# A change to a kernel

A Trainium2 kernel in raw Bass. Each change is traced through the code before it is run; then its result is given, and at the end why.

## The inputs

From the reference program:

~~~python
kernel_name = 'mk_prb_d2_jaxref_r8_e4f409'
~~~

The reference program's inputs, by name, type and shape:

~~~text
L0_attn_x: float32 [16, 512, 128]
L0_attn_Wq: float32 [128, 128]
L0_attn_Wk: float32 [128, 128]
L0_attn_Wv: float32 [128, 128]
L0_attn_Wo: float32 [128, 128]
L0_attn_W_down_kv: float32 [128, 32]
L0_attn_W_up_k: float32 [32, 128]
L0_attn_W_up_v: float32 [32, 128]
L0_ffn_g1: float32 [128]
L0_ffn_w_qkv: float32 [128, 384]
L0_ffn_w_o: float32 [128, 128]
L0_ffn_g2: float32 [128]
L0_ffn_w_router: float32 [128, 8]
L0_ffn_w1: float32 [8, 128, 256]
L0_ffn_w2: float32 [8, 256, 128]
L1_attn_w_qkv: float32 [128, 3072]
L1_attn_w_out: float32 [1024, 128]
L1_attn_ln_g: float32 [128]
L1_attn_ln_b: float32 [128]
L1_attn_mem_beta: float32 [1, 16, 1, 1]
L1_ffn_weight: float32 [128, 128]
L1_ffn_bias: float32 [128]
~~~

## The kernel

This version passes the check below. Parts that the changes do not touch are left out, as marked.

~~~python
from contextlib import ExitStack
import numpy as np
import concourse.bass as bass
from concourse import mybir
F32 = mybir.dt.float32
BF16 = mybir.dt.bfloat16
I32 = mybir.dt.int32
U32 = mybir.dt.uint32
ALU = mybir.AluOpType
ACT = mybir.ActivationFunctionType
AX = mybir.AxisListType
P = 128
# ... lines 13 to 27 left out
def clear(nc, sems):
    nums = sorted(s.num for s in sems)
# ... lines 30 to 34 left out
def fold_weights(nc, c, W):
    with ExitStack() as ctx:
        sb = lambda n, s, d=F32: ctx.enter_context(nc.sbuf_tensor(n, s, d))
        sem = lambda n: ctx.enter_context(nc.semaphore(n))
# ... lines 39 to 94 left out
def front(nc, c, W, nb, K=2):
    with ExitStack() as ctx:
# ... lines 97 to 113 left out
        x_in, stats, factors, normed, v_step, p_step = (sem(n) for n in "x_in stats factors normed v_step p_step".split())
        turned, turned_cp, pa, qa_cp, ka_cp, va_cp = (sem(n) for n in "turned turned_cp pa qa_cp ka_cp va_cp".split())
        pb, roped_ps, roped, vb_cp, squared, normsq, nmax = (sem(n) for n in "pb roped_ps roped vb_cp squared normsq nmax".split())
        part1, rest1, part2, part3, stored, ones_set = (sem(n) for n in "part1 rest1 part2 part3 stored ones_set".split())
# ... lines 118 to 122 left out
        with nc.Fori(0, nb // K) as i:
            clear(nc, sems)
            with nc.Block() as block:
                @block.sync
                def _(sp):
                    for k in range(K):
                        sp.dma_start(x[:, k], c["x"][bass.ds(i * K + k, 1)].rearrange("o (c p) d -> p (o c) d", p=P)).then_inc(x_in, 16)
                    n = 0
                    for k in range(K):
                        sp.wait_ge(normed, k + 1)
                        sp.dma_start(c["xn_d"][bass.ds(i * K + k, 1)].rearrange("o (c p) d -> p (o c) d", p=P), xn[:, k]).then_inc(stored, 16)
                        n += 1
                    for k in range(K):
                        for a in range(2):
                            sp.wait_ge((va_cp, vb_cp)[a], k + 1)
                            sp.dma_start(c["v_d"][bass.ds((i * K + k) * 2 + a, 1)].rearrange("o p f -> p (o f)"),
                                         v[:, k, a].rearrange("p c f -> p (c f)")).then_inc(stored, 16)
                            n += 1
                    for k in range(K):
                        for t in range(4):
                            sp.wait_ge(part3, 4 * k + t + 1)
                            dst = c["parts_d"][bass.ds((i * K + k) * 4 + t, 1)].rearrange("o s p f -> p (o s) f")
                            sp.dma_start(dst[:, 0:3], parts[:, k, t]).then_inc(stored, 16)
                            n += 1
                            if t % 2 == 0:
                                sp.dma_start(dst[:, 3:5], parts[:, k, t, 0:2]).then_inc(stored, 16)
                                n += 1
                    sp.wait_ge(stored, 16 * n)
                @block.gpsimd
                def _(pool):
# ... lines 153 to 168 left out
                    def split(k, t):
                        pool.wait_ge(part1, 4 * k + t + 1)
                        pool.tensor_tensor(res[:, k, t], qk[:, k, t], parts[:, k, t, 0], ALU.subtract).then_inc(rest1, 1)
                        pool.wait_ge(part2, 4 * k + t + 1)
                        pool.tensor_tensor(parts[:, k, t, 2], res[:, k, t], parts[:, k, t, 1], ALU.subtract).then_inc(part3, 1)
                    for k in range(K):
# ... lines 175 to 179 left out
                        split(k, 0)
                        split(k, 1)
# ... lines 182 to 184 left out
                        split(k, 2)
                        split(k, 3)
# ... lines 187 to 248 left out
                def _(dve):
# ... lines 250 to 282 left out
                    for k in range(K):
                        dve.wait_ge(normsq, k + 1)
                        for t in range(2):
                            ins = dve.tensor_reduce(W["nmax"][:, bass.ds(i * (2 * K) + 2 * k + t, 1)], ps[0:H, 4 * k + 2 + t, :], AX.X, ALU.max)
                        ins.then_inc(nmax, 1)
                    dve.wait_ge(nmax, K)
def attend(nc, c, W, nb):
    with ExitStack() as ctx:
# ... lines 291 to 309 left out
        on = sb("on", [P, KB, 2, NC, D])
# ... lines 311 to 314 left out
        v_in, filled, read_v, read_a, exped = (sem(n) for n in "v_in filled read_v read_a exped".split())
        pv, ot_cp, job, job_read, m_ready = (sem(n) for n in "pv ot_cp job job_read m_ready".split())
        m_in = [sem(f"m_in{n}") for n in range(4 * KB)]
        stored, v_step, p_step = (sem(n) for n in "stored v_step p_step".split())
# ... lines 319 to 338 left out
        for G, e in enumerate(groups):
# ... lines 340 to 345 left out
        for n, what in sorted(wishes, key=lambda w: w[0]):
# ... lines 347 to 363 left out
        with nc.Fori(0, nb // KB) as i:
            clear(nc, sems)
            with nc.Block() as block:
                @block.sync
                def _(sp):
                    def operand(dst, bb, t, rot, h0, nh, sem_):
                        src = c["parts_d"][bass.ds((i * KB + bb) * 4 + t, 1)][:, rot:rot + 3]
# ... lines 371 to 402 left out
                    for a in range(2 * KB):
                        sp.dma_start(v[:, a // 2, a % 2].rearrange("p c f -> p (c f)"),
                                     c["v_d"][bass.ds(i * (2 * KB) + a, 1)].rearrange("o p f -> p (o f)")).then_inc(v_in, 16)
# ... lines 406 to 410 left out
                    for _, load, n in sorted(steps, key=lambda w: w[0]):
                        load(n)
                    for bb in range(KB):
                        for a in range(2):
                            last = max(n for n, j in enumerate(jobs) if j[0] == "OT" and j[2][:2] == ("AT"[a], bb))
                            sp.wait_ge(job_read, last + 1)
                            sp.dma_start(c["on_d"][bass.ds((i * KB + bb) * 2 + a, 1)].rearrange("o p f -> p (o f)"),
                                         on[:, bb, a].rearrange("p c f -> p (c f)")).then_inc(stored, 16)
                    sp.wait_ge(stored, 16 * 2 * KB)
# ... lines 420 to 582 left out
def tail(nc, c, W, nb, K=2):
    with ExitStack() as ctx:
# ... lines 585 to 590 left out
        on, onT = sb("on", [P, K, 2, NC, D]), sb("onT", [P, K, 2, S])
# ... lines 592 to 596 left out
        on_t, on_cp, outp, h_sum, x1d, stats, factors, xfd, xft, xfc = (
            sem(n) for n in "on_t on_cp outp h_sum x1d stats factors xfd xft xfc".split())
        hdone, logit, lsub, lexp, probd, stored, v_step, p_step = (sem(n) for n in "hdone logit lsub lexp probd stored v_step p_step".split())
        flat = lambda ap: ap.rearrange("p c d -> p (c d)")
        with nc.Fori(0, nb // K) as i:
            clear(nc, sems)
            with nc.Block() as block:
                @block.sync
                def _(sp):
                    seq = lambda t, k: t[bass.ds(i * K + k, 1)].rearrange("o (c p) d -> p (o c) d", p=P)
                    for k in range(K):
                        for a in range(2):
                            sp.dma_start(flat(on[:, k, a]), c["on_d"][bass.ds((i * K + k) * 2 + a, 1)].rearrange("o p f -> p (o f)")).then_inc(loaded[k], 16)
                        sp.dma_start(x[:, k], seq(c["x"], k)).then_inc(loaded[k], 16)
                        sp.dma_start(xn[:, k], seq(c["xn_d"], k)).then_inc(loaded[k], 16)
                    for k in range(K):
                        sp.wait_ge(x1d, k + 1)
                        sp.dma_start(seq(c["x1_d"], k), x1[:, k]).then_inc(stored, 16)
                        sp.wait_ge(hdone, k + 1)
                        sp.dma_start(seq(c["h_d"], k), hs[:, k]).then_inc(stored, 16)
                    for k in range(K):
                        sp.wait_ge(xfd, k + 1)
                        sp.dma_start(seq(c["xf_d"], k), xf[:, k]).then_inc(stored, 16)
                    for k in range(K):
                        sp.wait_ge(probd, k + 1)
                        sp.dma_start(c["pr_d"][:, bass.ds(i * K + k, 1)].rearrange("p o c e -> p (o c) e"), pr[:, k]).then_inc(stored, 16)
                    sp.wait_ge(stored, 64 * K)
# ... lines 624 to 730 left out
def attend_any(nc, c, W, nb):
    with ExitStack() as ctx:
# ... lines 733 to 746 left out
        on, onT = sb("on", [P, NC, D]), sb("onT", [P, S])
        ps = ctx.enter_context(nc.psum_tensor("an_ps", [P, 8, 512], F32))
        x_in, turned, turned_cp, proj, k_cp, qv_cp, masked = (sem(n) for n in "x_in turned turned_cp proj k_cp qv_cp masked".split())
        scored, clipped, reduced, maxed, exped = (sem(n) for n in "scored clipped reduced maxed exped".split())
        transposed, evacuated, pv, ot_cp, ot_t = (sem(n) for n in "transposed evacuated pv ot_cp ot_t".split())
        zeroed, inverted, weighed, on_t, on_cp, projo, based, added, stored = (
            sem(n) for n in "zeroed inverted weighed on_t on_cp projo based added stored".split())
        S0, TP0, OT, OTT, M0, M1 = 0, 2, 4, 5, 6, 7
        LAST = UNITS + 14
        def wait(eng, s, n):
            if n > 0:
                eng.wait_ge(s, n)
        with nc.Fori(0, nb) as i:
            clear(nc, sems)
            with nc.Block() as block:
                @block.sync
                def _(sp):
                    seq = lambda t: t[bass.ds(i, 1)].rearrange("o (c p) d -> p (o c) d", p=P)
                    for dst, src in ((xn, "xn_d"), (x, "x"), (x1, "x1_d")):
                        sp.dma_start(dst[:], seq(c[src])).then_inc(x_in, 16)
                    sp.wait_ge(added, 1)
                    sp.dma_start(seq(c["h_d"]), hs[:]).then_inc(stored, 16)
                    sp.wait_ge(stored, 16)
# ... lines 770 to 888 left out
def route(nc, c, W, R):
    with ExitStack() as ctx:
        sb = lambda n, s, d=F32: ctx.enter_context(nc.sbuf_tensor("rt_" + n, s, d))
        sem = lambda n: ctx.enter_context(nc.semaphore(n))
# ... lines 893 to 900 left out
        ones, before = sb("ones", [P, P]), sb("before", [P, P])
# ... lines 902 to 910 left out
        pt = sb("pt", [P, 2, 2], BF16)
# ... lines 912 to 934 left out
        def _(dve):
# ... lines 936 to 988 left out
            with dve.Fori(0, NT // 2) as i:
                for b in range(2):
                    dve.wait_ge(placed, i * 2 + 1)
                    dve.tensor_copy(pt[:, b], ptid[:, bass.ds(i * 2 + b, 1)].rearrange("p a b -> p (a b)"))
                    dve.tensor_tensor(onehot[:, b].rearrange("p (e s) -> p e s", e=E), slots[:],
                                      pos[:, :, bass.ds(i * 2 + b, 1)].broadcast_to([P, E, CAP]), ALU.is_equal).then_inc(hot, 1)
# ... lines 995 to 1002 left out
        def _(pe):
# ... lines 1004 to 1011 left out
            with pe.Fori(0, NT // 2) as i:
                for b in range(2):
                    pe.wait_ge(hot, i * 2 + b + 1)
                    for m in range(3):
                        w = min(512, E * CAP - 512 * m)
                        ins = pe.matmul(ps[0:2, 3 + m, 0:w], pt[:, b], onehot[:, b, 512 * m:512 * m + w],
# ... lines 1018 to 1023 left out
def experts(nc, c, W, R):
    with ExitStack() as ctx:
        sb = lambda n, s, d=F32: ctx.enter_context(nc.sbuf_tensor("ex_" + n, s, d))
        sem = lambda n: ctx.enter_context(nc.semaphore(n))
# ... lines 1028 to 1043 left out
        def _(pool):
            for m in range(2 * E):
                pool.indirect_dma_start(xe[0:HALF, m, :], None, c["xf_d"].rearrange("b s d -> (b s) d"),
                                        bass.IndirectOffsetOnAxis(rows[0:HALF, m, 0:1], 0)).then_inc(fetched[m // 2], 16)
                pool.indirect_dma_start(ge[0:HALF, m, :], None, c["gate_d"],
                                        bass.IndirectOffsetOnAxis(rows[0:HALF, m, 1:2], 0)).then_inc(fetched[m // 2], 16)
            for m in range(2 * E):
# ... lines 1051 to 1053 left out
                pool.indirect_dma_start(c["h_d"].rearrange("b s d -> (b s) d"),
                                        bass.IndirectOffsetOnAxis(rows[0:HALF, m, 0:1], 0), ye[0:HALF, m, :], None,
                                        compute_op=ALU.add).then_inc(summed, 16)
            pool.wait_ge(summed, 32 * E)
        @block.tensor
        def _(pe):
            for e in range(E):
                b = e % 2
                pe.wait_ge(fetched[e], 64)
                if e >= 2:
                    pe.wait_ge(turned_cp, e - 1)
                for k in range(2):
                    ins = pe.transpose(ps[:, b, k * HALF:(k + 1) * HALF], xe[0:HALF, 2 * e + k, :], W["ident"][0:HALF, 0:HALF])
                ins.then_inc(turned, 1)
                pe.wait_ge(turned_cp, e + 1)
                pe.wait_ge(s_in, 32)
                if e >= 2:
                    pe.wait_ge(relued, e - 1)
                for f in range(2):
                    ins = pe.matmul(ps[:, 2 + b, f * CAP:(f + 1) * CAP], w1[:, e, f * P:(f + 1) * P], xeT[:, b], start=True, stop=True)
                ins.then_inc(hidden, 1)
                pe.wait_ge(relued, e + 1)
                if e >= 2:
                    pe.wait_ge(scaled, e - 1)
                for k in range(2):
                    for f in range(2):
                        ins = pe.matmul(ps[0:HALF, 4 + b, k * D:(k + 1) * D], hT[:, b, f, k * HALF:(k + 1) * HALF], w2[:, e, f, :],
                                        start=(f == 0), stop=(f == 1))
                ins.then_inc(out, 1)
        @block.scalar
        def _(act):
            for e in range(E):
                b = e % 2
                act.wait_ge(turned, e + 1)
                act.copy(xeT[:, b], ps[:, b, 0:CAP]).then_inc(turned_cp, 1)
                act.wait_ge(hidden, e + 1)
                act.activation(hT[:, b].rearrange("p f s -> p (f s)"), ps[:, 2 + b, 0:2 * CAP], ACT.Relu).then_inc(relued, 1)
        @block.vector
        def _(dve):
            for e in range(E):
                dve.wait_ge(out, e + 1)
                for k in range(2):
                    m = 2 * e + k
                    ins = dve.tensor_scalar(ye[0:HALF, m, :], ps[0:HALF, 4 + e % 2, k * D:(k + 1) * D], ge[0:HALF, m, e:e + 1], None, ALU.mult)
# ... lines 1098 to 1104 stand in the diff
QMAX = 448.0
Q_ROUND = 1.5 * 2.0 ** 20
Q_LEAST = 2.0 ** -6
def quantize(dve, link, dst, src, scale, tmp, mag):
    link(dve.tensor_scalar(tmp, src, scale, None, ALU.mult))
    link(dve.tensor_scalar(mag.bitcast(I32), tmp.bitcast(I32), 0x7F800000, None, ALU.bitwise_and))
    link(dve.tensor_scalar(mag, mag, Q_LEAST, Q_ROUND, ALU.max, ALU.mult))
    link(dve.tensor_tensor(tmp, tmp, mag, ALU.add))
    return dve.tensor_tensor(dst, tmp, mag, ALU.subtract)
def scale_factors(nc, c, V):
    with ExitStack() as ctx:
        sb = lambda n, s, d=F32: ctx.enter_context(nc.sbuf_tensor("sf_" + n, s, d))
        sem = lambda n: ctx.enter_context(nc.semaphore(n))
        NL = 4
        h = sb("h", [P, 2, NT // NL, D])
        st, mv = sb("st", [P, NT // NL, 6]), sb("mv", [P, NT // NL, 2])
        ve, rstd = sb("ve", [P, NT // NL]), sb("rstd", [P, NT // NL])
        half = sb("half", [P, NT // NL])
        lohi, am = sb("lohi", [P, 2, NT // NL]), sb("am", [P, NL, 2])
        top = sb("top", [P, 2])
        row, mrow, srow = sb("row", [2, P]), sb("mrow", [2, 1]), sb("srow", [2, 1])
        dia = sb("dia", [2, 2])
        ones2 = sb("ones2", [2, P])
        w, wT, tmp, mag = sb("w", [P, D]), sb("wT", [P, D]), sb("tmp", [P, D]), sb("mag", [P, D])
        beta = sb("beta", [P, H])
        ps = ctx.enter_context(nc.psum_tensor("sf_ps", [P, 8, 512], F32))
        s_w, s_h = sem("sf_w"), [sem("sf_h0"), sem("sf_h1")]
        step, stat, fact, used = sem("sf_step"), sem("sf_stat"), sem("sf_fact"), sem("sf_used")
        pe_s, act_s, halves = sem("sf_pe"), sem("sf_act"), sem("sf_halves")
        loads = [(V["wqkv"][:], c["w1qkv"]), (V["wout"][:], c["wout"].rearrange("(j p) d -> p j d", p=P)),
                 (V["g"][:], c["ln_g"]), (V["b"][:], c["ln_b"]), (V["bias"][:], c["bias"]), (beta[:], c["beta"]),
                 (V["ident"][:], c["ident"]), (V["cos"][:], c["cos1"]), (V["sin"][:], c["sin1"]), (V["mask"][:], c["mask1"]),
                 (w[:], c["wffn"])]
        block = ctx.enter_context(nc.Block())
        h_all = c["h_d"].rearrange("b (k p) d -> p (b k) d", p=P)
        K = NT // NL
        @block.sync
        def _(sp):
            for n in range(NL):
                if n >= 2:
# ... lines 1145 to 1206 left out
            link(dve.tensor_copy(wT[:], ps[:, 0, 0:D]))
            dve.wait_ge(act_s, 1)
            link(dve.tensor_scalar(V["beta"][:], V["beta"][:], 1.0, None, ALU.add))
            link(dve.reciprocal(V["beta"][:], V["beta"][:]))
            link(dve.tensor_scalar(V["rest"][:], V["beta"][:], -1.0, 1.0, ALU.mult, ALU.add))
            dve.wait_ge(pe_s, 2)
            link(dve.tensor_reduce(mrow[:], ps[0:2, 1, 0:P], AX.X, ALU.max))
            link(dve.tensor_scalar(mrow[:], mrow[:], 1e-12, None, ALU.max))
            link(dve.reciprocal(srow[:], mrow[:]))
            link(dve.tensor_scalar(srow[:], srow[:], QMAX, None, ALU.mult))
            dve.tensor_scalar(dia[:], V["ident"][0:2, 0:2], srow[:, 0:1], None, ALU.mult).then_inc(used, 1)
            dve.wait_ge(pe_s, 3)
            link(dve.tensor_copy(V["qs"][:, 0:2], ps[:, 2, 0:2]))
            link(dve.reciprocal(V["qs"][:, 2:4], V["qs"][:, 0:2]))
            link(dve.tensor_tensor(V["qs"][:, 4:5], V["qs"][:, 2:3], V["qs"][:, 3:4], ALU.mult))
            link(quantize(dve, link, V["wq"][:], wT[:], V["qs"][:, 1:2], tmp[:], mag[:]))
def scan(nc, c, V, out, nseg):
    with ExitStack() as ctx:
        sb = lambda n, s, d=F32: ctx.enter_context(nc.sbuf_tensor("sc_" + n, s, d))
        sems = []
        def sem(n):
            sems.append(ctx.enter_context(nc.semaphore("sc_" + n)))
            return sems[-1]
        ht, xn, xnn = sb("ht", [P, 2, BG, D]), sb("xn", [P, BG, D]), sb("xnn", [P, BG, D])
        y, hb = sb("y", [P, 2, BG, D]), sb("hb", [P, 2, BG, D])
        st, mv, sc = sb("st", [P, BG, 6]), sb("mv", [P, BG, 2]), sb("sc", [P, 4, BG])
        tq, mq, xq = sb("tq", [P, BG, D]), sb("mq", [P, BG, D]), sb("xq", [P, BG, D], BF16)
        xT, xqT = sb("xT", [P, 2, S]), sb("xqT", [P, 2, S], BF16)
        uu = V["uu"]
        sig = [sb("sq", [P, 4, S]), sb("sk", [P, 4, S])]
        skN = sb("skN", [P, 4, BG, P])
        ol = sb("ol", [P, 4, BG, 2, DH])
        ee, relu = sb("ee", [P, 2, S]), sb("relu", [P, 2, S])
        ra, rb = sb("ra", [P, 2, S]), sb("rb", [P, 2, S])
        rot = [sb("qr", [P, 2, S]), sb("kr", [P, 2, S])]
        GH = 2 * BG
        ss, pT = sb("ss", [P, 2, GH, SEG]), sb("pT", [P, 4, GH, SEG])
        mx, sm = sb("mx", [P, GH]), sb("sm", [P, 4, GH])
        rk, rq = sb("rk", [P, GH]), sb("rq", [P, GH])
        t1, t2 = sb("t1", [P, 2, GH, DH]), sb("t2", [P, 2, GH, DH])
        oT = sb("oT", [P, 2, S])
        ps = ctx.enter_context(nc.psum_tensor("sc_ps", [P, 8, 512], F32))
        names = ("h_in0 h_in1 stat fact xn_d xnn_d xq_d step xt xt_c xqt xqt_c hb_d ffn ffn_c vp v_c pj ex mn rp sn sg add_d sS skt skc "
                 "smask sx se pt pvd old kr_s qr_s kd ud qd od up mu ott otc oproj ydone stored").split()
        G = {n: sem(n) for n in names}
        h_seg = c["h_d"].rearrange("(g f) (s i) d -> f s i g d", f=B1, i=SEG)
        o_seg = out.rearrange("(g f) (s i) d -> f s i g d", f=B1, i=SEG)
        def wait(eng, name, n):
            if n > 0:
                eng.wait_ge(G[name], n)
        flat = lambda ap: ap.rearrange("p g d -> p (g d)")
        by_pos = lambda ap: ap.rearrange("p (n i) -> p n i", i=SEG)
        table = lambda name, q: V[name][:, q].unsqueeze(1).broadcast_to([P, S // SEG, SEG])
        def linker(eng):
            count = [0]
            def link(ins):
                count[0] += 1
                ins.then_inc(G["step"], 1)
                eng.wait_ge(G["step"], count[0])
            return link
        def load(sp, seg, j):
            for f in range(B1):
                sp.dma_start(ht[32 * f:32 * f + 32, j % 2], h_seg[f, bass.ds(seg, 1)].rearrange("o i g d -> (o i) g d")).then_inc(G[f"h_in{j % 2}"], 16)
        def wait_h(eng, j):
            wait(eng, f"h_in{j % 2}", 64 * max(1, (j + 1) // 2))
        def moments(dve, link, j, n, k):
            src = (ht[:, j % 2], xn)[k]
            if k == 0:
                wait_h(dve, j)
            else:
                wait(dve, "xn_d", n)
            for g in range(BG):
                ins = dve.bn_stats(st[:, g], src[:, g])
            link(ins)
            for g in range(BG):
                ins = dve.bn_aggr(mv[:, g], st[:, g])
            link(ins)
            dve.tensor_scalar(sc[:, 2 * k], mv[:, :, 1], 1e-5, None, ALU.add).then_inc(G["stat"], 1)
        def root(pool, n, k):
            wait(pool, "stat", 2 * (n - 1) + k + 1)
            pool.tensor_tensor(sc[:, 2 * k + 1], sc[:, 2 * k], V["mhalf"][:, 0:BG], ALU.pow).then_inc(G["fact"], 1)
        def normalize(dve, j, n, k):
            dst, src = (xn, xnn)[k], (ht[:, j % 2], xn)[k]
            wait(dve, "fact", 2 * (n - 1) + k + 1)
            wait(dve, "xt", n - 1)
            for g in range(BG):
                ins = dve.tensor_scalar(dst[:, g], src[:, g], mv[:, g, 0:1], sc[:, 2 * k + 1, g:g + 1], ALU.subtract, ALU.mult)
            ins.then_inc(G[("xn_d", "xnn_d")[k]], 1)
        def add_bias(pool, j):
            wait_h(pool, j)
            pool.tensor_tensor(hb[:, j % 2], ht[:, j % 2], V["bias"][:].unsqueeze(1).broadcast_to([P, BG, D]), ALU.add).then_inc(G["hb_d"], 1)
# ... lines 1298 to 1316 left out
        def prepare(seg):
            with nc.Block() as block:
                @block.sync
                def _(sp):
                    load(sp, seg, 0)
                @block.vector
                def _(dve):
                    link = linker(dve)
                    for k in range(2):
                        moments(dve, link, 0, 1, k)
                        normalize(dve, 0, 1, k)
                    round_fp8(dve, link, 1)
                @block.gpsimd
                def _(pool):
                    for k in range(2):
                        root(pool, 1, k)
                    add_bias(pool, 0)
                @block.tensor
                def _(pe):
                    turn_x(pe, 0, 1)
                    turn_xq(pe, 1, 1)
                @block.scalar
                def _(act):
                    take_x(act, 0, 0, 1)
                    take_xq(act, 1, 0, 1)
        PT = PER * PAIRS
        STEPS = PT + 4
        inside = lambda p: 0 <= p < PT
        starts = range(0, PT, PAIRS)
        def turn(seg, more):
            readied = {j: PAIRS * (j - 1) for j in range(1, PER + (1 if more else 0))}
            at_step = lambda s, off: [j for j, first in readied.items() if s == first + off]
            users, freed = {}, []
            def user(key, name, count):
                users[key] = len(freed)
                freed.append((name, count))
            for s in range(STEPS):
                if s < PT:
                    user(("q", s), "rp", 2 * s + 1)
                    user(("v", s), "v_c", s + 1)
                    user(("k", s), "rp", 2 * s + 2)
                for j in at_step(s, 5):
# ... lines 1359 to 1366 stand in the diff
                    wait(pe, *freed[users[key] - 2])
# ... lines 1368 to 1379 stand in the diff
                            sp.dma_start(o_seg[f, bass.ds(seg + j, 1)].rearrange("o i g d -> (o i) g d"), y[32 * f:32 * f + 32, j % 2]).then_inc(G["stored"], 16)
                        if j + 3 in readied:
                            wait(sp, "xn_d", j + 1)
                            wait(sp, "hb_d", j + 1)
                            load(sp, seg + j + 3, j + 3)
                    sp.wait_ge(G["stored"], 64 * PER)
                @block.gpsimd
                def _(pool):
                    def features(n):
                        p, which = divmod(n, 2)
                        wait(pool, "mn", n + 1)
                        wait(pool, "qr_s", p - 3)
                        wait(pool, "skt", p - 3)
                        pool.tensor_tensor(sig[which][:, p % 4], ee[:, n % 2], relu[:, n % 2], ALU.add).then_inc(G["sg"], 1)
                        wait(pool, "rp", n + 1)
                        pool.tensor_tensor(by_pos(rb[:, n % 2]), by_pos(rb[:, n % 2]), table("sin", which), ALU.mult).then_inc(G["sn"], 1)
                        wait(pool, "sn", n + 1)
                        wait(pool, "sS", p - 1)
                        pool.tensor_tensor(rot[which][:, p % 2], ra[:, n % 2], rb[:, n % 2], ALU.add).then_inc(G["add_d"], 1)
                    for s in range(STEPS):
                        p = s - 2
                        if s < PT:
                            features(2 * s)
                        if inside(p):
                            new = uu[:, p % PAIRS, :, :, 0:DH]
                            wait(pool, "kd", p + 1)
                            wait(pool, "pvd", p + 1)
                            pool.tensor_tensor(new, new, t1[:, p % 2].rearrange("p (g h) d -> p g h d", h=2), ALU.subtract).then_inc(G["ud"], 1)
                        if s < PT:
                            features(2 * s + 1)
                        if inside(p):
                            wait(pool, "qd", p + 1)
                            wait(pool, "old", p + 1)
                            o = ol[:, p % 4].rearrange("p g h d -> p (g h d)")
                            pool.tensor_tensor(o, o, t2[:, p % 2].rearrange("p c d -> p (c d)"), ALU.add).then_inc(G["od"], 1)
                        for j in at_step(s, 1):
                            root(pool, j, 0)
                        for j in at_step(s, 3):
                            root(pool, j, 1)
                            wait(pool, "ffn_c", j - 1)
                            add_bias(pool, j)
                @block.tensor
                def _(pe):
                    def project(n):
                        p, which = divmod(n, 2)
                        free_bank(pe, "qk"[which], p)
                        col = 1024 * which + p % PAIRS * P
                        pe.matmul(ps[:, bank_of("qk"[which], p), :], V["wqkv"][:, col:col + P], xT[:, p // PAIRS % 2], start=True, stop=True).then_inc(G["pj"], 1)
                    def values(p):
                        free_bank(pe, "v", p)
                        col = 2048 + p % PAIRS * P
                        for g in range(BG):
                            ins = pe.matmul(ps[:, bank_of("v", p), g * P:(g + 1) * P], xT[:, p // PAIRS % 2, g * P:(g + 1) * P], V["wqkv"][:, col:col + P],
                                            start=True, stop=True)
                        ins.then_inc(G["vp"], 1)
                    def recall(p, which, done):
                        for g in range(BG):
                            for f in range(B1):
                                at_ = g * P + 32 * f
                                ins = pe.matmul(ps[32 * f:32 * f + 32, 2 + g // 2, (g % 2) * 2 * VE:(g % 2 + 1) * 2 * VE],
                                                sig[which][:, p % 4, at_:at_ + 32], V["mem"][:, p % PAIRS, 4 * g + f, :], start=True, stop=True)
                        ins.then_inc(G[done], 1)
                    def update(p, fs):
                        for f in fs:
                            for g in range(BG):
                                for hh in range(2):
                                    ins = pe.matmul(ps[64 * hh:64 * hh + 64, 4 + f % 2, g * VE:(g + 1) * VE],
                                                    skN[32 * f:32 * f + 32, p % 4, g, 64 * hh:64 * hh + 64],
                                                    uu[32 * f:32 * f + 32, p % PAIRS, g, hh, :], start=True, stop=True)
                        ins.then_inc(G["up"], 1)
                    for s in range(STEPS):
                        if s < PT:
                            if s in starts:
                                wait(pe, "xt_c", s // PAIRS)
# ... lines 1454 to 1456 left out
                        if inside(p):
                            wait(pe, "sg", 2 * p + 2)
                            wait(pe, "v_c", p + 1)
                            wait(pe, "qd", p)
                            wait(pe, "mu", 2 * (p - PAIRS + 1))
                            recall(p, 1, "kr_s")
                            wait(pe, "pt", p + 1)
                            wait(pe, "skc", p + 1)
                            wait(pe, "otc", p - 1)
                            for g in range(BG):
                                for hh in range(2):
                                    for f in range(B1):
                                        ch = 2 * g + hh
                                        ins = pe.matmul(ps[32 * f:32 * f + 32, 6, ch * DH:(ch + 1) * DH], pT[32 * f:32 * f + 32, p % 4, ch, :],
                                                        uu[32 * f:32 * f + 32, p % PAIRS, g, hh, 0:DH], start=True, stop=True)
                            ins.then_inc(G["pvd"], 1)
                        p = s - 1
                        if inside(p):
                            wait(pe, "add_d", 2 * p + 2)
                            wait(pe, "mu", 2 * (s - 3))
# ... lines 1477 to 1487 left out
                        if inside(p):
                            wait(pe, "kd", p + 1)
                            recall(p, 0, "qr_s")
                        p = s - 1
                        if inside(p):
                            wait(pe, "sg", 2 * p + 2)
                            wait(pe, "old", p)
                            for g in range(BG):
                                ins = pe.transpose(ps[:, 6, g * P:(g + 1) * P], sig[1][:, p % 4, g * P:(g + 1) * P], V["ident"][:])
                            ins.then_inc(G["skt"], 1)
                        p = s - 3
                        if inside(p):
                            wait(pe, "ud", p + 1)
                            wait(pe, "skc", p + 1)
                            wait(pe, "smask", min(s, PT))
                            wait(pe, "mu", 2 * p)
                            update(p, (0, 1))
                            wait(pe, "od", p + 1)
                            wait(pe, "skc", min(s, PT))
                            wait(pe, "old", min(p + 2, PT))
                            wait(pe, "otc", p)
                            for g in range(BG):
                                ins = pe.transpose(ps[:, 6, g * P:(g + 1) * P], ol[:, p % 4, g].rearrange("p h d -> p (h d)"), V["ident"][:])
                            ins.then_inc(G["ott"], 1)
                        p = s - 4
                        if inside(p):
                            h = p % PAIRS
                            wait(pe, "otc", p + 1)
                            if h == 0:
                                wait(pe, "ydone", p // PAIRS)
                            for g in range(BG):
                                ins = pe.matmul(ps[:, 7, g * P:(g + 1) * P], oT[:, p % 2, g * P:(g + 1) * P], V["wout"][:, h],
                                                start=(h == 0 and g == 0), stop=(h == PAIRS - 1 and g == BG - 1))
                            ins.then_inc(G["oproj"], 1)
                        p = s - 3
                        if inside(p):
                            wait(pe, "mu", 2 * p + 1)
                            update(p, (2, 3))
                        for j in at_step(s, 5):
                            free_bank(pe, "x", j)
                            turn_x(pe, bank_of("x", j), j)
# ... lines 1529 to 1536 stand in the diff
                                ins = pe.matmul(ps[:, bank_of("ffn", j), g * P:(g + 1) * P], xqT[:, j % 2, g * P:(g + 1) * P], V["wq"][:], start=True, stop=True)
                            ins.then_inc(G["ffn"], 1)
                @block.scalar
                def _(act):
                    def features(n):
                        x = ps[:, bank_of("qk"[n % 2], n // 2), :]
                        wait(act, "pj", n + 1)
                        wait(act, "sg", n - 1)
                        act.activation(ee[:, n % 2], x, ACT.Relu, scale=-1.0)
                        act.activation(relu[:, n % 2], x, ACT.Relu).then_inc(G["ex"], 1)
                        wait(act, "ex", n + 1)
                        act.activation(ee[:, n % 2], ee[:, n % 2], ACT.Exp, scale=-1.0).then_inc(G["mn"], 1)
                    for s in range(STEPS):
                        if s < PT:
                            features(2 * s)
                            wait(act, "vp", s + 1)
                            wait(act, "up", 2 * (s - PAIRS + 1))
                            act.copy(uu[:, s % PAIRS, :, :, 0:DH], ps[:, bank_of("v", s), :].rearrange("p (g h d) -> p g h d", h=2, d=DH)).then_inc(G["v_c"], 1)
                            features(2 * s + 1)
                        p = s - 1
                        if inside(p):
                            wait(act, "sx", p + 1)
                            act.activation(ss[:, p % 2], ss[:, p % 2], ACT.Exp).then_inc(G["se"], 1)
                            wait(act, "skt", p + 1)
                            wait(act, "up", 2 * (p - 3))
                            act.copy(skN[:, p % 4].rearrange("p g r -> p (g r)"), ps[:, 6, :]).then_inc(G["skc"], 1)
                        p = s - 3
                        if inside(p):
                            wait(act, "ott", p + 1)
                            wait(act, "oproj", p - 1)
                            act.copy(oT[:, p % 2], ps[:, 6, :]).then_inc(G["otc"], 1)
                        for j in at_step(s, 5):
                            take_x(act, bank_of("x", j), j, j)
                        for j in at_step(s, 6):
                            take_xq(act, bank_of("xq", j), j, j)
                @block.vector
                def _(dve):
                    link = linker(dve)
                    def rope(n):
                        x = ps[:, bank_of("qk"[n % 2], n // 2), :]
# ... lines 1577 to 1582 left out
                    def update(p, k):
                        wait(dve, "up", 2 * p + k + 1)
                        for hh in range(2):
                            rows = slice(64 * hh, 64 * hh + 64)
                            m = V["mem"][rows, p % PAIRS].rearrange("p (g f) v -> p f g v", f=B1)[:, 2 * k:2 * k + 2, :, hh * VE:(hh + 1) * VE]
                            ins = dve.tensor_tensor(m, m, ps[rows, 4:6, 0:BG * VE].rearrange("p b (g v) -> p b g v", g=BG), ALU.add)
                        ins.then_inc(G["mu"], 1)
                    def share(name, p):
                        h = p % PAIRS
                        return V[name][:, 2 * h:2 * h + 2].unsqueeze(1).broadcast_to([P, BG, 2])
                    for s in range(STEPS):
# ... lines 1594 to 1596 left out
                        if inside(p):
                            wait(dve, "kr_s", p + 1)
                            link(dve.reciprocal(rk[:].rearrange("p (b c) -> p b c", b=2), recalled[:, :, :, DH]))
                            wait(dve, "ud", p - 1)
                            dve.tensor_tensor(by_bank(t1[:, p % 2]), recalled[:, :, :, 0:DH],
                                              bc(rk[:].rearrange("p (b c) -> p b c", b=2), DH), ALU.mult).then_inc(G["kd"], 1)
                            wait(dve, "pvd", p + 1)
                            wait(dve, "pt", p + 1)
                            wait(dve, "ott", p - 3)
                            dve.tensor_tensor(ol[:, p % 4].rearrange("p g h d -> p (g h) d"), ps[:, 6, :].rearrange("p (c d) -> p c d", d=DH),
                                              bc(sm[:, p % 4], DH), ALU.mult).then_inc(G["old"], 1)
                        p = s - 1
                        if inside(p):
                            wait(dve, "sS", p + 1)
                            by_head = ss[:, p % 2].rearrange("p (g h) j -> p h g j", h=2)
                            dve.tensor_tensor(by_head, ps[:, 4:6, 0:P].rearrange("p b (g j) -> p b g j", j=SEG),
                                              V["mask"][:].unsqueeze(1).unsqueeze(1).broadcast_to([P, 2, BG, SEG]), ALU.add).then_inc(G["smask"], 1)
                            wait(dve, "smask", p + 1)
                            link(dve.tensor_reduce(mx[:], ss[:, p % 2], AX.X, ALU.max))
                            dve.tensor_tensor(ss[:, p % 2], ss[:, p % 2], bc(mx[:], SEG), ALU.subtract).then_inc(G["sx"], 1)
                        if s < PT:
                            rope(2 * s + 1)
                        p = s - 2
                        if inside(p):
                            wait(dve, "qr_s", p + 1)
                            r = rq[:].rearrange("p (b c) -> p b c", b=2)
                            link(dve.tensor_scalar(r, recalled[:, :, :, DH], 1e-6, None, ALU.add))
                            link(dve.reciprocal(rq[:], rq[:]))
                            pairs = rq[:].rearrange("p (g h) -> p g h", h=2)
                            link(dve.tensor_tensor(pairs, pairs, share("beta", p), ALU.mult))
                            wait(dve, "od", p - 1)
                            dve.tensor_tensor(by_bank(t2[:, p % 2]), recalled[:, :, :, 0:DH], bc(r, DH), ALU.mult).then_inc(G["qd"], 1)
                        p = s - 3
                        if inside(p):
                            update(p, 0)
                        p = s - 1
                        if inside(p):
                            wait(dve, "se", p + 1)
                            dve.transpose(pT[:, p % 4].rearrange("p c j -> p (c j)"), ss[:, p % 2].rearrange("p c j -> p (c j)"))
                            s_ = sm[:, p % 4]
                            link(dve.tensor_reduce(s_, ss[:, p % 2], AX.X, ALU.add))
                            link(dve.reciprocal(s_, s_))
                            pairs = s_.rearrange("p (g h) -> p g h", h=2)
                            dve.tensor_tensor(pairs, pairs, share("rest", p), ALU.mult).then_inc(G["pt"], 1)
                        p = s - 3
                        if inside(p):
                            update(p, 1)
                        for k in range(2):
                            for j in at_step(s, 2 * k + 1):
                                moments(dve, link, j, j, k)
                            for j in at_step(s, 2 * k + 2):
# ... lines 1648 to 1655 stand in the diff
                            dve.scalar_tensor_tensor(flat(y[:, j % 2]), ps[:, bank_of("ffn", j), :], V["qs"][:, 4:5], flat(hb[:, j % 2]),
                                                     ALU.mult, ALU.add).then_inc(G["ffn_c"], 1)
                        p = s - 4
                        if inside(p) and p % PAIRS == PAIRS - 1:
                            j = p // PAIRS
                            wait(dve, "oproj", p + 1)
                            wait(dve, "ffn_c", j + 1)
                            dve.tensor_tensor(flat(y[:, j % 2]), flat(y[:, j % 2]), ps[:, 7, :], ALU.add).then_inc(G["ydone"], 1)
        clear(nc, sems)
        prepare(0)
        if nseg > PER:
            with nc.Fori(0, nseg // PER - 1) as i:
                clear(nc, sems)
                turn(i * PER, True)
        clear(nc, sems)
        turn(nseg - PER, False)
def block1_tensors(nc, ctx):
    sb = lambda n, s, d=F32: ctx.enter_context(nc.sbuf_tensor("v_" + n, s, d))
    shapes = dict(wqkv=[P, 3072], wout=[P, PAIRS, D], g=[P, 1], b=[P, 1], bias=[P, D], beta=[P, H], rest=[P, H],
                  ident=[P, P], cos=[P, 2, SEG], sin=[P, 2, SEG], mask=[P, SEG], qs=[P, 5], mem=[P, PAIRS, NB, 2 * VE],
                  uu=[P, PAIRS, BG, 2, VE], mhalf=[P, BG])
    V = {n: sb(n, s) for n, s in shapes.items()}
    V["wq"], V["ident_bf"] = sb("wq", [P, D], BF16), sb("ident_bf", [P, P], BF16)
    return V
def weights(nc, ctx):
    sb = lambda n, s, d=F32: ctx.enter_context(nc.sbuf_tensor("w_" + n, s, d))
    shapes = dict(wqA=[P, D], mk=[P, D], mv=[P, D], woA=[P, D], woB=[P, D], wB=[P, 5 * D], ident=[P, P],
                  decay=[P, NC, S], cmask=[P, S], hsum=[P, H], g2b=[P, D], wr=[P, E], mhalf=[P, 64],
                  nmax=[H, 2 * NB])
    W = {n: sb(n, s) for n, s in shapes.items()}
    W["ident_bf"], W["cmaskT"], W["flag"] = sb("ident_bf", [P, P], BF16), sb("cmaskT", [P, P], BF16), sb("flag", [1, 1], I32)
    return W
def shape_constants():
    f32 = np.float32
    pos = np.arange(S, dtype=f32)
    d = np.exp(f32(-0.01 * 0.01) * np.abs(pos[:, None] - pos[None, :])).astype(f32)
    decay = d.reshape(NC, P, S).transpose(1, 0, 2).copy()
    cmask = np.zeros((P, S), f32)
    cmask[:, S - P:] = np.where(np.arange(P)[None, :] <= np.arange(P)[:, None], 0.0, MASKED)
    hsum = (np.arange(P)[:, None] % H == np.arange(H)[None, :]).astype(f32)
    cmaskT = np.where(np.arange(P)[:, None] <= np.arange(P)[None, :], 0.0, MASKED).astype(f32)
    theta = (f32(10000.0) ** (f32(-2.0) * (np.arange(HD // 2, dtype=f32) / HD))).astype(f32)
    ang = (pos[:, None] * theta[None, :]).astype(f32)
    feature = np.arange(P) // H
# ... lines 1700 to 1766 left out
~~~

## The check

Each version is built for the chip and then run in the instruction-level simulator with its race detector on. The run must end, and the outputs must be finite and agree with the reference within bounds. A version can fail by a data race, a semaphore race, a deadlock, NaN or inf, wrong values, a read of memory that it has not written, or a refusal by the build. The simulator fills memory that was never written with NaN and refuses most reads of bytes that still belong to an earlier tile.

## Change 1, to the kernel above

~~~diff
--- before.py
+++ after.py
@@ -1098,7 +1098,7 @@
                 ins.then_inc(scaled, 1)
 B1, SEG, DH = 4, 32, 64
 NSEG = S // SEG
-PER = 2
+PER = 4
 BG = NB // B1
 PAIRS = H // 2
 VE = DH + 1
@@ -1359,8 +1359,8 @@
                     user(("x", j), "xt_c", j)
                 for j in at_step(s, 6):
                     user(("xq", j), "xqt_c", j)
-                if s - 1 in starts:
-                    user(("ffn", (s - 1) // PAIRS), "ffn_c", (s - 1) // PAIRS + 1)
+                if s - 7 in starts:
+                    user(("ffn", (s - 7) // PAIRS), "ffn_c", (s - 7) // PAIRS + 1)
             bank_of = lambda *key: users[key] % 2
             def free_bank(pe, *key):
                 if users[key] >= 2:
@@ -1368,12 +1368,8 @@
             with nc.Block() as block:
                 @block.sync
                 def _(sp):
-                    for j in sorted(readied):
-                        if j > 2:
-                            wait(sp, "xn_d", j - 2)
-                            wait(sp, "hb_d", j - 2)
-                        if j <= 2:
-                            load(sp, seg + j, j)
+                    for j in sorted(readied)[:2]:
+                        load(sp, seg + j, j)
                     for j in range(PER):
                         wait(sp, "ydone", j + 1)
                         for f in range(B1):
@@ -1529,8 +1525,8 @@
                         for j in at_step(s, 6):
                             free_bank(pe, "xq", j)
                             turn_xq(pe, bank_of("xq", j), j)
-                        if s - 1 in starts:
-                            j = (s - 1) // PAIRS
+                        if s - 7 in starts:
+                            j = (s - 7) // PAIRS
                             free_bank(pe, "ffn", j)
                             wait(pe, "xqt_c", j)
                             for g in range(BG):
@@ -1648,8 +1644,8 @@
                                 normalize(dve, j, j, k)
                         for j in at_step(s, 5):
                             round_fp8(dve, link, j)
-                        if s - 1 in starts:
-                            j = (s - 1) // PAIRS
+                        if s - 7 in starts:
+                            j = (s - 7) // PAIRS
                             wait(dve, "ffn", j + 1)
                             wait(dve, "hb_d", j)
                             wait(dve, "stored", 64 * (j - 1))
~~~

### Trace

1. The diff, hunk by hunk.
 - Hunk 1: `PER = 4`. It sets `PT = PER * PAIRS`, `readied`, the trips of the store loop, `nseg // PER - 1` and `seg`.
 - Hunk 2: the user `("ffn", j)` of the two rotating PSUM banks is registered at step 8j+7 instead of 8j+1, still freed by `ffn_c` j+1.
 - Hunk 3: SP issues loads for the first two entries of `readied`. This touches `ht` and `h_in0/h_in1`.
 - Hunk 4: PE issues the `ffn` matmuls at step 8j+7. This touches `xqT`, `ffn` and a rotating bank.
 - Hunk 5: DVE writes `y[:, j % 2]` at step 8j+7. This touches `hb`, `ffn`, `hb_d`, `stored` and `ffn_c`.

2. Constants. `ps[:, 7, g * P:...]` over BG groups fills at most one 512-column bank, and `xT` is `[P, 2, S]` over the same groups. The 1024 query columns give PAIRS = 8, consistent with BG = 4, S = 512, NSEG = 16. With PER = 4, PT = 32 and STEPS = 36. If `nseg` is NSEG, the Fori runs 16//4-1 = 3 trips at seg 0, 4, 8, then `turn(12, False)`. The highest load in the Fori is seg 8 + 4 = 12; the last turn loads up to 12 + 3 = 15. Indices stay inside. No scan tile printed here is shaped by PER, so space does not move.

3. Loads. `readied` is {1:0, 2:8, 3:16, 4:24}, without 4 in the last turn. SP loads 1 into `ht` slot 1 and 2 into slot 0 at once. Is slot 0 still in use? Segment 0 was normalized and biased in the preceding block, so it is free.
 After `ydone` 1, `j + 3 in readied` holds for j = 0: SP waits `xn_d` 1 and `hb_d` 1, then loads 3 into slot 1. The readers of h_1 are `moments`, `normalize` k=0 and `add_bias`, covered by those two counts. For j = 1, load 4 goes to slot 0 behind `xn_d` 2 and `hb_d` 2.
 `wait_h` asks 64, 64, 128, 128 for j = 1..4. Slot 1 gets 64 then 128, slot 0 likewise. The second load on each semaphore starts only after both consumers passed the first wait, so these counts are unambiguous.

4. Could load 3 or 4 arrive too late and lock up? `ydone` 1 comes at s = 11 (p = 7) and `moments(3)` at s = 17. `ydone` 2 comes at s = 19 and `moments(4)` at s = 25. The need follows the release, so no cycle.

5. The rotating banks. At step 7 the order of users is q7, v7, k7, ffn0, then q8, v8, k8. The wait is on `freed[users[key] - 2]`: ffn0 waits for v7 (`v_c` 8), and v8 waits for ffn0 (`ffn_c` 1). Can DVE reach `ffn_c` 1 without PE step 8? Its printed step-7 work asks for `kr_s` 6, `pvd` 6, `sS` 7, `qr_s` 6 and `up` 10, which belong to PE's step 7 ahead of ffn. The projection placement lines are left out, but their three users per step are unchanged. Closed by the `freed` table, which is recomputed in the new order.

6. `xqT`. The ffn of segment j reads `xqT[:, j % 2]` at 8j+7, and the next writer of that slot is `take_xq(j+2)` at 8j+14. The body of `take_xq` is left out, but it evacuates a transpose that PE issues after ffn(j). The Trainium skill's TensorE page says matmuls start and complete in program order, so a wait on that transpose covers the read. The read also follows `wait(pe, "xqt_c", j)`.

7. `hb`. DVE reads `hb[:, 0]` for j = 0 at step 7. `add_bias(2)` rewrites slot 0 at step 11, after `wait(pool, "ffn_c", 1)`. For j = 1 at step 15, `add_bias(3)` at step 19 waits `ffn_c` 2. Each write waits for the exact reader, and DVE waits `hb_d` j before its read. Closed.

8. `y`. SP stores segment j with four DMAs, each `.then_inc(G["stored"], 16)`, after `ydone` j+1. DVE reuses the slot behind `wait(dve, "stored", 64 * (j - 1))`.
 With PER = 2, j was 0 or 1 and the count was -64 or 0, so the helper `if n > 0` dropped the wait. With PER = 4, j = 2 at step 23 waits 64 and j = 3 at step 31 waits 128. These waits become live for the first time.

9. Can the 64 at j = 2 be met by something other than the four stores of segment 0? SP's sequence is: `ydone` 1, four stores of `y[:, 0]`, waits on `xn_d` and `hb_d`, load 3, `ydone` 2, four stores of `y[:, 1]`. No wait on `stored` stands between the two sets. `ydone` 2 is raised by DVE at step 19, four steps before its own wait at step 23. Thus up to eight DMAs, worth 128, may be in flight on `stored` when DVE asks for 64.
 For example, three segment-0 stores (48) plus one segment-1 store (16) make 64 while the fourth segment-0 store still reads its 32 partitions of `y[:, 0]`. Partial increments mix in the same way.

10. Does the shared SP queue order them? The Trainium skill's DMA page says completion is not FIFO per issuing engine. It also warns that when two DMAs in flight share one semaphore, early completions of the later one can fill the count awaited for the earlier. The queue therefore does not close the suspicion.
 Does another chain? `ydone` 2 follows DVE's add and the output projection, and neither waits for `stored`. The loads' semaphores say nothing about the stores. The earlier passing uses are different: `h_in` is split by slot and refilled only after its waiters, `fetched[m // 2]` is split by expert, `loaded[k]` by sequence, and `sp.wait_ge(G["stored"], 64 * PER)` takes the whole total.

11. For j = 3 the case repeats. The wait is 128 at step 31, while segment 2's four stores are released by `ydone` 3 at step 27. Those can replace late increments of segment 1. The final wait of 256 takes every increment and is sound, but comes too late for the overwrites.

12. Remaining places. Output waits cannot deadlock: segment 0's stores depend only on `ydone` 1. `xT` slots and the modulo-four buffers keep their step distances, since only the number of periods grew. The last ffn is at step 31 and its `ydone` at step 35, inside STEPS = 36.

13. Weighing. Loads, banks, `hb` and `xqT` close. The one fault is the newly live cumulative wait on `stored`: 64 at step 23 can be reached by increments of either of two store sets. It also leaves the overwrite of `y[:, 0]` unordered with a store's read, but the ambiguous wait comes before that write. The forecast is a semaphore race at this wait; the remaining doubt is whether the detector treats stores from one queue as ordered.

Verdict before the run: it fails with a semaphore race (chance of passing: 24 in 100).

### Result

The version failed with a semaphore race.

~~~text
SemaphoreRace: DVE (I-23648) waits for semaphore $153 sc_stored >= 128, which can be met by SP (I-15088) (incremented it to 80), SP (I-15089) (incremented it to 96), SP (I-15090) (incremented it to 112), SP (I-15091) (incremented it to 128) and also by SP (I-15093) (incremented it to 144), SP (I-15094) (incremented it to 160), SP (I-15095) (incremented it to 176), SP (I-15096) (incremented it to 192): on hardware the wait may pass after either.
~~~

## Trying a fix

Step 11 found this fault. DVE's `sc_stored >= 128` is the j = 3 wait; I-15088 to I-15091 are segment 1's stores, I-15093 to I-15096 segment 2's. `y` slots need separate counts, in `names`, the store's increment, DVE's wait and SP's final wait.

~~~diff
--- before.py
+++ after.py
@@ -1248,5 +1248,5 @@
         ps = ctx.enter_context(nc.psum_tensor("sc_ps", [P, 8, 512], F32))
         names = ("h_in0 h_in1 stat fact xn_d xnn_d xq_d step xt xt_c xqt xqt_c hb_d ffn ffn_c vp v_c pj ex mn rp sn sg add_d sS skt skc "
-                 "smask sx se pt pvd old kr_s qr_s kd ud qd od up mu ott otc oproj ydone stored").split()
+                 "smask sx se pt pvd old kr_s qr_s kd ud qd od up mu ott otc oproj ydone stored0 stored1").split()
         G = {n: sem(n) for n in names}
         h_seg = c["h_d"].rearrange("(g f) (s i) d -> f s i g d", f=B1, i=SEG)
@@ -1374,10 +1374,11 @@
                         wait(sp, "ydone", j + 1)
                         for f in range(B1):
-                            sp.dma_start(o_seg[f, bass.ds(seg + j, 1)].rearrange("o i g d -> (o i) g d"), y[32 * f:32 * f + 32, j % 2]).then_inc(G["stored"], 16)
+                            sp.dma_start(o_seg[f, bass.ds(seg + j, 1)].rearrange("o i g d -> (o i) g d"), y[32 * f:32 * f + 32, j % 2]).then_inc(G[f"stored{j % 2}"], 16)
                         if j + 3 in readied:
                             wait(sp, "xn_d", j + 1)
                             wait(sp, "hb_d", j + 1)
                             load(sp, seg + j + 3, j + 3)
-                    sp.wait_ge(G["stored"], 64 * PER)
+                    for b in range(2):
+                        sp.wait_ge(G[f"stored{b}"], 32 * PER)
                 @block.gpsimd
                 def _(pool):
@@ -1649,5 +1650,5 @@
                             wait(dve, "ffn", j + 1)
                             wait(dve, "hb_d", j)
-                            wait(dve, "stored", 64 * (j - 1))
+                            wait(dve, f"stored{j % 2}", 64 * (j // 2))
                             dve.scalar_tensor_tensor(flat(y[:, j % 2]), ps[:, bank_of("ffn", j), :], V["qs"][:, 4:5], flat(hb[:, j % 2]),
                                                      ALU.mult, ALU.add).then_inc(G["ffn_c"], 1)
~~~

At j = 2 and j = 3 DVE waits for 64 on its own slot, which only segment 0's or segment 1's four stores can supply. Segment 2's and 3's stores follow a `ydone` raised after that wait. Each final count is 32 * 4 = 128, all increments of a slot. One more semaphore is needed, and it joins `sems` for `clear`. The remaining risks are a left-out use of `stored` and a fault the first one hid. Chance of passing: 88 in 100.

The patched version passed the check.

The run confirms that a count per `y` slot removes the race and that no further fault stops the simulator's check; the patched version was not run on a chip. The patch cures the fault. It gives up no overlap and no part of the change, at the price of one semaphore. The edits ran together, so none is proven alone. The printed code shows no other place to mend.

## Why change 1 failed

The deciding rule is on the Trainium skill's DMA page: a wait for one set of DMAs must not be reachable by the increments of a later set in flight on the same semaphore. The four stores of one set may share it, because the wait asks for their full total. With `PER = 2` the helper dropped this wait, so no intermediate count of `stored` was ever awaited.

The reported pair is the last turn's: one number stands between I-15091 and I-15093, which leaves no room for the four DMAs of load 4.

A chip could be harmed there: segment 2's increments from faster SDMA engines may fill the 128, and `y[:, 1]` may be overwritten while a slower engine still reads it for segment 1's stores.

The trace in hindsight. The forecast was right, by the mechanism of step 9, but the pair reported is step 11's. False: step 10, "The loads' semaphores say nothing about the stores". Load 3 follows segment 0's stores on SP, and DVE takes `h_in1` 128 at step 17, before `ydone` 2 at step 19; the DMA page says an increment lands after every earlier write of its SDMA engine. So step 9's "up to eight DMAs" and step 13's 64 are likely ordered, if loads and stores use the same engines. Step 11's "the case repeats" overlooks load 4, taken at step 25 before `ydone` 3 in the Fori; the last turn lacks it. The result settles step 13's doubt about queue order for the 128, and the patched version's pass agrees with the steps that closed the other places.

To carry over. When a larger trip count makes a dropped cumulative DMA wait live, check whether later DMAs on that semaphore can be issued before the wait passes. If they can, their increments must be ordered after the counted ones or go to another semaphore, in the last turn too, where an intervening load may be missing.
